# A change to a kernel

A Trainium2 kernel in raw Bass. Each change is traced through the code before it is run; then its result is given, and at the end why.

## The inputs

From the reference program:

~~~python
kernel_name = 'mk_seq_postln_d1_jaxref_r8_dfd1be'
_drawn_inputs = setup_inputs
def setup_inputs(seed: int=0):
    np.random.seed(seed)
    _w = jnp.asarray
    def _L0_attn_setup():
        import jax, jax.numpy as jnp
        import numpy as np
        EPS = 1e-06
        def _rmsnorm(x, w):
            ms = jnp.mean(jnp.square(x), axis=-1, keepdims=True)
            return x * jax.lax.rsqrt(ms + EPS) * w
        key = jax.random.key(seed)
        k1, k2, k3 = jax.random.split(key, 3)
        B, T, D = (4, 512, 128)
        d_inner = D
        x = jax.random.normal(k1, (B, T, D), dtype=jnp.float32)
        w_norm = jnp.ones((D,), dtype=jnp.float32)
        W_in = jax.random.normal(k2, (D, 3 * d_inner), dtype=jnp.float32) / np.sqrt(D)
        lambda_log = jnp.full((d_inner,), -0.5, dtype=jnp.float32)
        W_out = jax.random.normal(k3, (d_inner, D), dtype=jnp.float32) / np.sqrt(d_inner)
        return {'x': x, 'w_norm': w_norm, 'W_in': W_in, 'lambda_log': lambda_log, 'W_out': W_out}
    _L0_attn_in = _L0_attn_setup()
    def _L0_ffn_setup():
        import jax, jax.numpy as jnp
        import numpy as np
        HIDDEN = 128
        INTER = 256
        NUM_EXPERTS = 8
        TOPK = 2
        STD = 0.02
        key = jax.random.key(seed)
        k1, k2, k3, k4 = jax.random.split(key, 4)
        return {'hidden_states': jax.random.normal(k1, (1, 256, HIDDEN), dtype=jnp.float32), 'w1': jax.random.normal(k2, (NUM_EXPERTS, 2 * INTER, HIDDEN), dtype=jnp.float32) * STD, 'w2': jax.random.normal(k3, (NUM_EXPERTS, HIDDEN, INTER), dtype=jnp.float32) * STD, 'router_w': jax.random.normal(k4, (NUM_EXPERTS, HIDDEN), dtype=jnp.float32) * STD}
    _L0_ffn_in = _L0_ffn_setup()
    _d = {'L0_attn_x': _L0_attn_in['x'], 'L0_attn_w_norm': _L0_attn_in['w_norm'], 'L0_attn_W_in': _L0_attn_in['W_in'], 'L0_attn_lambda_log': _L0_attn_in['lambda_log'], 'L0_attn_W_out': _L0_attn_in['W_out'], 'L0_ffn_w1': _L0_ffn_in['w1'], 'L0_ffn_w2': _L0_ffn_in['w2'], 'L0_ffn_router_w': _L0_ffn_in['router_w']}
    _x0 = _d['L0_attn_x']
    _d['L0_attn_x'] = jax.random.normal(jax.random.fold_in(jax.random.key(seed), 1), (8, 1024, 128), dtype=_x0.dtype)
    del _x0
    return _d
def setup_inputs(seed=0):
    import zlib
    import numpy as np
    out = dict(_drawn_inputs(seed))
    spreads = {'L0_attn_w_norm': (1.0, 0.6), 'L0_attn_lambda_log': (-0.5, 0.6)}
    factors = {'L0_ffn_w1': 8.0, 'L0_ffn_w2': 8.0, 'L0_ffn_router_w': 8.0}
    for name, (base, spread) in spreads.items():
        noise = np.random.default_rng([zlib.crc32(name.encode()), seed]).standard_normal(out[name].shape)
        drawn = base * np.exp(spread * noise) if base else spread * noise
        out[name] = jnp.asarray(drawn.astype(out[name].dtype))
    for name, factor in factors.items():
        out[name] = (out[name] * factor).astype(out[name].dtype)
    return out
~~~

## The kernel

This version passes the check below. Parts that the changes do not touch are left out, as marked.

~~~python
import concourse.bass as bass
from concourse import mybir
from contextlib import ExitStack
F32 = mybir.dt.float32
BF16 = mybir.dt.bfloat16
I32 = mybir.dt.int32
ALU = mybir.AluOpType
ACT = mybir.ActivationFunctionType
AX = mybir.AxisListType
P = 128
D = 128
E = 8
INTER = 256
SEQ = 1024
GROUP = 512
TPG = GROUP // P
SEQ_GROUPS = SEQ // GROUP
CHUNK_SEQS = (1, 2, 2, 2, 1)
CHUNKS = len(CHUNK_SEQS)
GROUPS = [SEQ_GROUPS * q for q in CHUNK_SEQS]
TILES = [TPG * g for g in GROUPS]
BLOCKS = [2 * t + E - 1 for t in TILES]
FIRST_GROUP = [sum(GROUPS[:c]) for c in range(CHUNKS + 1)]
FIRST_BLOCK = [sum(BLOCKS[:c]) for c in range(CHUNKS + 1)]
ALL_BLOCKS = FIRST_BLOCK[CHUNKS]
MAX_GROUPS, MAX_TILES, MAX_BLOCKS = max(GROUPS), max(TILES), max(BLOCKS)
ROWS_RING = 4
GATHER_RING = 8
W_STRIDE = 2 * INTER + 2 * D
W_TURNS = 12
RESULTS_AFTER = GATHER_RING + 4
HOTS = 4
HOT_RING = 8
RMS_EPS = 1e-6
LN_EPS = 1e-5
LOWEST = -3.0e38
RSQRT_MAGIC = float(0x5F3759DF)
def mixer_parts(c):
    groups, parts = GROUPS[c], []
    hot_ticks = 2 * TILES[c] // HOTS
    hots = -4 - hot_ticks
    parts += [(-3, "token_lists", 0), (-4, "block_experts", 0), (-5, "exps", 0)]
    parts += [(hots + q, "hots", q) for q in range(hot_ticks)]
    parts += [(hots + 1 + q, "hot_sums", q) for q in range(hot_ticks)]
    parts += [(hots - 4, "rank", 0), (hots - 2, "slots", 0), (hots - 1, "slots", 1)]
    parts += [(hots - 7, "pick", 0), (hots - 6, "pick", 1)]
    logits = hots - 7 - groups
    for g in range(groups):
        parts += [(logits - 3 + g, "x1", g), (logits - 1 + g, "turn_x1", g), (logits + g, "logits", g)]
    parts += [(logits - 5, "x1_stats", 0), (logits - 4, "x1_stats", 1)]
    recur = logits - 7 - 3 * groups
    for g in range(groups):
        at = recur + 3 * g
        parts += [(at, "recur", g), (at + 1, "scan", g), (at + 3, "mix", g), (at + 4, "residual", g)]
        if g % SEQ_GROUPS == 0:
            parts += [(at - 2, "gelu", g)]
        first = recur - 8 + 3 * g
        parts += [(first - 3, "normalise", g), (first - 1, "turn_x", g)]
        parts += [(first + k, "project", (g, k)) for k in range(3)]
    parts += [(recur - 13, "rms", 0), (recur - 12, "rms", 1)]
    parts += [(recur - 13 - groups + g, "squares", g) for g in range(groups)]
    return parts
def combine_parts(c):
    parts = [(9, "weights", 0)]
    for g in range(GROUPS[c]):
        at = 14 + 8 * g
        parts += [(at, "first", g), (at + 1, "second", g), (at + 2, "out_bn", g), (at + 6, "out", g)]
    parts = [p for p in parts if p[1] != "out"]
    parts += [(at + 3, "out_stats", 0), (at + 4, "out_stats", 1)]
    parts += [(at + 5 + g, "out", g) for g in range(GROUPS[c])]
    return parts
def schedule():
    ticks = {}
    for c in reversed(range(CHUNKS)):
        for t, name, arg in mixer_parts(c):
            ticks.setdefault(FIRST_BLOCK[c] + t, []).append((name, c, arg))
    free = 0
    for c in range(CHUNKS):
        parts = sorted(combine_parts(c), key=lambda part: part[0])
        base = max(FIRST_BLOCK[c + 1], free - parts[0][0])
        for t, name, arg in parts:
            ticks.setdefault(base + t, []).append((name, c, arg))
        free = base + parts[-1][0] + 1
    first = min(ticks)
    for q in range(W_TURNS):
        ticks[-W_TURNS - 16 + q].append(("turn_weights", 0, q))
    return first, max(ticks) + 1, ticks
FIRST_TICK, END_TICK, SCHEDULE = schedule()
BANK_T_USES = [part for t in range(FIRST_TICK, END_TICK) for part in SCHEDULE.get(t, ())
               if part[0] in ("turn_x", "turn_x1", "mix")]
TURNS = [part for part in BANK_T_USES if part[0] != "mix"]
def run_parts(tick, work):
    for name, c, arg in SCHEDULE.get(tick, ()):
        if name in work:
            work[name](c, arg)
def run_blocks(tick, lags):
    for lag, work in lags:
        n = tick - lag
        if 0 <= n < ALL_BLOCKS:
            c = max(c for c in range(CHUNKS) if FIRST_BLOCK[c] <= n)
            work(c, n - FIRST_BLOCK[c], n)
def moe_layer(nc, x, w_norm, w_in, lambda_log, w_out, w1, w2, router_w, out):
    x_rows = x.rearrange("b t d -> (b t) d")
    out_rows = out.rearrange("b t d -> (b t) d")
    def group_view(rows, g):
        r0 = g * GROUP
        return rows[r0:r0 + GROUP, :].rearrange("(p j) d -> p (j d)", j=TPG)
    x1_dram = [nc.dram_tensor(f"x1_rows_{c}", [GROUP * GROUPS[c], D], F32, kind="Internal").ap() for c in range(CHUNKS)]
    slot_dram = [nc.dram_tensor(f"slot_rows_{c}", [BLOCKS[c] * P, D], F32, kind="Internal").ap()
                 for c in range(CHUNKS)]
    with ExitStack() as ctx:
        def sb(name, shape, dt=F32):
            return ctx.enter_context(nc.sbuf_tensor(name, shape, dt))
        def bank(name):
            return ctx.enter_context(nc.psum_tensor(name, [P, 512], F32))
        def sem(name):
            return ctx.enter_context(nc.semaphore(name))
        w_in_raw = sb("w_in_raw", [P, 3 * D])
        w_in_sb = sb("w_in_sb", [P, 3 * D])
        w_out_sb = sb("w_out_sb", [P, D])
        w_norm_sb = sb("w_norm_sb", [P, 1])
        lam_log = sb("lam_log", [P, 1])
        lam = sb("lam", [P, 1])
        w_out_raw = sb("w_out_raw", [P, D])
        router_t = sb("router_t", [P, E])
        w_t = sb("w_t", [P, E * W_STRIDE])
        ident = sb("ident", [P, P])
        before = sb("before", [P, P], BF16)
        ones = sb("ones", [P, P], BF16)
        lane_iota = sb("lane_iota", [P, P])
        block_iota = sb("block_iota", [P, MAX_BLOCKS])
        token_f = sb("token_f", [P, MAX_TILES])
        first_key = sb("first_key", [P, MAX_TILES, E])
        block_no = sb("block_no", [P, MAX_BLOCKS, E])
        x_in = sb("x_in", [P, 2, MAX_TILES, D])
        square_junk = sb("square_junk", [P, MAX_TILES, D])
        sumsq = sb("sumsq", [P, MAX_TILES])
        rms_inv = sb("rms_inv", [P, MAX_TILES])
        nr_half, nr_tmp = ([sb(f"{name}_{k}", [P, MAX_TILES]) for k in range(3)] for name in ("nr_half", "nr_tmp"))
        nr_int = [sb(f"nr_int_{k}", [P, MAX_TILES], I32) for k in range(3)]
        x_norm = sb("x_norm", [P, 2, GROUP])
        x_norm_t = sb("x_norm_t", [P, 2, GROUP])
        tanh_a = sb("tanh_a", [P, MAX_GROUPS, GROUP])
        tanh_r = sb("tanh_r", [P, MAX_GROUPS, GROUP])
        value = sb("value", [P, SEQ_GROUPS, GROUP])
        gelu_v = sb("gelu_v", [P, SEQ_GROUPS, GROUP])
        gate_a = sb("gate_a", [P, GROUP])
        u1 = sb("u1", [P, GROUP])
        u2 = sb("u2", [P, GROUP])
        state = sb("state", [P, 2, GROUP])
        z = sb("z", [P, MAX_TILES, D])
        stats = sb("stats", [P, MAX_TILES, 6])
        mean = [sb(f"mean_{k}", [P, MAX_TILES]) for k in range(2)]
        mean_diff = [sb(f"mean_diff_{k}", [P, MAX_TILES]) for k in range(2)]
        var = [sb(f"var_{k}", [P, MAX_TILES]) for k in range(2)]
        rstd = sb("rstd", [P, MAX_TILES])
        neg_mean_rstd = sb("neg_mean_rstd", [P, MAX_TILES])
        x1 = [sb(f"x1_{k}", [P, MAX_TILES, D]) for k in range(3)]
        x1_t = sb("x1_t", [P, 2, GROUP])
        logits = sb("logits", [P, MAX_TILES, E])
        top1 = sb("top1", [P, MAX_TILES])
        top2 = sb("top2", [P, MAX_TILES])
        top_gap = [sb(f"top_gap_{k}", [P, MAX_TILES]) for k in range(2)]
        route_a = sb("route_a", [P, MAX_TILES, E])
        route_b = sb("route_b", [P, MAX_TILES])
        pick = sb("pick", [P, 2, MAX_TILES, E])
        picked = {tiles: sb(f"picked_{tiles}", [P, tiles + 1, E], BF16) for tiles in sorted(set(TILES))}
        shifted = [sb(f"shifted_{k}", [P, MAX_TILES, E]) for k in range(2)]
        exp_logits = [sb(f"exp_logits_{k}", [P, MAX_TILES, E]) for k in range(3)]
        exp_gap = [sb(f"exp_gap_{k}", [P, MAX_TILES]) for k in range(3)]
        exp_sum = sb("exp_sum", [P, MAX_TILES])
        weight = sb("weight", [P, 2, MAX_TILES])
        count_i = sb("count_i", [P, E], I32)
# ... lines 174 to 223 left out
        gates_ready = sem("gates_ready")
        gelu_ready = sem("gelu_ready")
        state_ready = sem("state_ready")
# ... lines 227 to 261 left out
        def fills(ring, k, blocks):
            return (blocks - k + ring - 1) // ring
        def og_fills(c, g):
            return 16 * 2 * TPG * sum(g < GROUPS[h] for h in range(c))
        def project_bank(c, k):
            return (ps_p, ps_h[0], ps_h[1])[k] if c == 0 else ps_p
        def w_bank(q):
            return (ps_y, ps_u)[q % 2]
        block = ctx.enter_context(nc.Block())
        @block.sync
        def _(sp):
            def load_x(c):
                if c >= 2:
                    sp.wait_ge(z_ready, FIRST_GROUP[c - 1])
                for g in range(GROUPS[c]):
                    sp.dma_start(x_in[:, c % 2, g * TPG:(g + 1) * TPG, :].rearrange("p j d -> p (j d)"),
                                 group_view(x_rows, FIRST_GROUP[c] + g)).then_inc(x_loaded[c], 16)
            def next_x(c, g):
                if g == GROUPS[c] - 1 and c + 2 < CHUNKS:
                    load_x(c + 2)
            def store_x1(c, g):
                sp.wait_ge(x1_ready, FIRST_GROUP[c] + g + 1)
                sp.dma_start(group_view(x1_dram[c], g),
                             x1[c % 3][:, g * TPG:(g + 1) * TPG, :].rearrange("p j d -> p (j d)")
                             ).then_inc(x1_stored[c], 16)
            def store_block(c, b, n):
                sp.wait_ge(rows_ready, n + 1)
                sp.dma_start(slot_dram[c][b * P:(b + 1) * P, :], rows_out[:, n % ROWS_RING, :]
                             ).then_inc(rows_stored[n % ROWS_RING], 16)
            def store_out(c, g):
                sp.wait_ge(fin_ready, FIRST_GROUP[c] + g + 1)
                sp.dma_start(group_view(out_rows, FIRST_GROUP[c] + g),
                             fin[:, g * TPG:(g + 1) * TPG, :].rearrange("p j d -> p (j d)")
                             ).then_inc(out_stored[c], 16)
# ... lines 296 to 306 left out
            for t in range(FIRST_TICK, END_TICK):
                run_blocks(t, ((3, store_block),))
                run_parts(t, {"residual": next_x, "x1": store_x1, "out": store_out})
            for c in range(CHUNKS):
                sp.wait_ge(out_stored[c], 16 * GROUPS[c])
        @block.gpsimd
        def _(gp):
# ... lines 314 to 328 left out
            nc.gpsimd.iota(token_f[:].rearrange("p (g j) -> p g j", j=TPG),
                           pattern=[[GROUP, MAX_GROUPS], [1, TPG]], base=0, channel_multiplier=TPG,
                           **small).then_inc(consts_ready, 1)
            nc.gpsimd.iota(first_key[:], pattern=[[0, MAX_TILES], [-1, E]], base=E, channel_multiplier=0,
                           **small).then_inc(consts_ready, 1)
            nc.gpsimd.iota(block_no[:], pattern=[[1, MAX_BLOCKS], [0, E]], base=0, channel_multiplier=0,
                           **small).then_inc(consts_ready, 1)
            def gather_block(c, b, n):
                if b == 0:
                    gp.wait_ge(x1_stored[c], 16 * GROUPS[c])
                    gp.wait_ge(tokens_known, c + 1)
                if n >= GATHER_RING:
                    gp.wait_ge(xg_turned, n - GATHER_RING + 1)
                gp.indirect_dma_start(xg[n % GATHER_RING][:], None, x1_dram[c],
                                      bass.IndirectOffsetOnAxis(ap=token_of[c % 2][:, b:b + 1], axis=0)
                                      ).then_inc(xg_ready[n % GATHER_RING], 16)
            def gather_result(c, m):
                k, i = m % 2, m // 2
                if m == 0:
                    for place in range(ROWS_RING):
                        gp.wait_ge(rows_stored[place], 16 * fills(ROWS_RING, place, FIRST_BLOCK[c + 1]))
                if c >= 1 and m % (2 * TPG) == 0:
                    gp.wait_ge(s_done, FIRST_GROUP[c - 1] + min(m // (2 * TPG) + 1, GROUPS[c - 1]))
                gp.indirect_dma_start(og[:, k, i, :], None, slot_dram[c],
                                      bass.IndirectOffsetOnAxis(ap=slot_i[c % 3][:, k, i:i + 1], axis=0)
                                      ).then_inc(og_ready[i // TPG], 16)
            results = [(c, m) for c in range(CHUNKS) for m in range(2 * TILES[c])]
            for c in range(CHUNKS):
                for b in range(BLOCKS[c]):
                    n = FIRST_BLOCK[c] + b
                    gather_block(c, b, n)
                    if results and n >= FIRST_BLOCK[results[0][0] + 1] + RESULTS_AFTER:
                        gather_result(*results.pop(0))
            for c, m in results:
                gather_result(c, m)
        PE = mybir.EngineType.PE
        CONSTS = 9 + len(picked)
        @block.tensor
        def _(pe):
            pe.wait_ge(consts_ready, CONSTS)
            pe.wait_ge(w_ready, 16 * 5)
            def free_bank_t(part):
                at = BANK_T_USES.index(part)
                if at and BANK_T_USES[at - 1][0] == "mix":
                    pe.wait_ge(z_ready, sum(use[0] == "mix" for use in BANK_T_USES[:at]))
                elif at:
                    pe.wait_ge(turn_copied, sum(use[0] != "mix" for use in BANK_T_USES[:at]))
            def turn_x(c, g):
                n = FIRST_GROUP[c] + g
                pe.wait_ge(xn_ready, n + 1)
                free_bank_t(("turn_x", c, g))
                t = ps_t[:].rearrange("p (q j) -> p j q", j=TPG)
                for j in range(TPG):
                    last = nc.tensor.transpose(t[:, j, :], x_norm[:, n % 2, j * D:(j + 1) * D], ident[:])
                last.then_inc(turned, 1)
            def project(c, g_k):
                g, k = g_k
                n = FIRST_GROUP[c] + g
                m = 3 * n + k
                if k == 0:
                    pe.wait_ge(turn_copied, TURNS.index(("turn_x", c, g)) + 1)
                if c >= 1:
                    pe.wait_ge(gates_ready, m)
                elif m >= 3:
                    pe.wait_ge(gates_ready, m - 2)
                nc.tensor.matmul(project_bank(c, k)[:], w_in_sb[:, k * D:(k + 1) * D], x_norm_t[:, n % 2, :],
                                 start=True, stop=True).then_inc(proj_ready, 1)
            def mix(c, g):
                n = FIRST_GROUP[c] + g
                pe.wait_ge(state_ready, n + 1)
                free_bank_t(("mix", c, g))
                st = state[:, n % 2, :].rearrange("p (q j) -> p j q", j=TPG)
                for j in range(TPG):
                    last = nc.tensor.matmul(ps_t[:, j * D:(j + 1) * D], st[:, j, :], w_out_sb[:],
                                            start=True, stop=True)
                last.then_inc(mixed, 1)
            def turn_x1(c, g):
                pe.wait_ge(x1_ready, FIRST_GROUP[c] + g + 1)
                free_bank_t(("turn_x1", c, g))
                for j in range(TPG):
                    last = nc.tensor.transpose(ps_t[:, j * P:(j + 1) * P], x1[c % 3][:, g * TPG + j, :], ident[:])
                last.then_inc(turned, 1)
            def logits_of(c, g):
                n = FIRST_GROUP[c] + g
                pe.wait_ge(turn_copied, TURNS.index(("turn_x1", c, g)) + 1)
                if c >= 1 and g == 0:
                    pe.wait_ge(tokens_known, c)
                for j in range(TPG):
                    last = nc.tensor.matmul(ps_logits[:, g * TPG + j, :], x1_t[:, n % 2, j * P:(j + 1) * P],
                                            router_t[:], start=True, stop=True)
                last.then_inc(logits_done, 1)
            def rank(c, _):
                tiles, picks = TILES[c], picked[TILES[c]]
                pe.wait_ge(logits_read, c + 1)
                pe.wait_ge(picked_ready, c + 1)
                nc.tensor.matmul(ps_rank[:, 0:tiles + 1, :], before[:], picks[:], start=True, stop=False)
                for i in range(tiles):
                    rest = tiles - i
                    last = nc.tensor.matmul(ps_rank[:, i + 1:tiles + 1, :], ones[:],
                                            picks[:, i:i + 1, :].to_broadcast([P, rest, E]),
                                            start=False, stop=(i == tiles - 1))
                last.then_inc(rank_ready, 1)
            def hot_sums(c, q):
                if q == 0:
                    pe.wait_ge(rank_read, c + 1)
                for m in range(q * HOTS, (q + 1) * HOTS):
                    n = 2 * FIRST_GROUP[c] * TPG + m
                    pe.wait_ge(hot_ready, n + 1)
                    nc.tensor.matmul(ps_token[:, 0:BLOCKS[c]], lane_hot[:, n % HOT_RING, :],
                                     block_hot[:, n % HOT_RING, 0:BLOCKS[c]],
                                     start=(m == 0), stop=(m == 2 * TILES[c] - 1)).then_inc(hot_used, 1)
            def turn_weights(_, q):
                if q == 0:
                    pe.wait_ge(experts_in, 32)
                if q >= 2:
                    pe.wait_ge(w_t_ready, q - 1)
                for j in range(4):
                    m = 4 * q + j
                    raw = w1_raw[:, m, :] if m < 4 * E else w2_raw[:, m - 4 * E, :]
                    last = nc.tensor.transpose(w_bank(q)[:, j * P:(j + 1) * P], raw, ident[:])
                last.then_inc(w_turned, 1)
            weights_at = {}
            def up(c, b, n):
                if b == 0:
                    pe.wait_ge(experts_known, c + 1)
                if n == 0:
                    pe.wait_ge(w_t_ready, W_TURNS)
                weights_at[n] = nc.values_load(w_at[c % 2][0:1, b:b + 1], engines=(PE,), min_val=0,
                                               max_val=(E - 1) * W_STRIDE,
                                               skip_runtime_bounds_check_because="the expert is capped at E - 1")
                pe.wait_ge(xg_t_ready, n + 1)
                nc.tensor.matmul(ps_h[n % 2][:], xg_t[:, n % 2, :], w_t[:, bass.ds(weights_at[n], 2 * INTER)],
                                 start=True, stop=True).then_inc(h_ready, 1)
            def turn_rows(c, b, n):
                pe.wait_ge(xg_ready[n % GATHER_RING], 16 * (n // GATHER_RING + 1))
                if b == 0 and n >= 1:
                    pe.wait_ge(xg_t_ready, n)
                nc.tensor.transpose(ps_x[:, 0:P], xg[n % GATHER_RING][:], ident[:]).then_inc(xg_turned, 1)
            def down(c, b, n):
                pe.wait_ge(y_t_ready, n + 1)
                at = weights_at.pop(n)
                for j in range(2):
                    last = nc.tensor.matmul(ps_u[:, 0:D], y_t[:, n % 2, j * P:(j + 1) * P],
                                            w_t[:, bass.ds(at + (2 * INTER + j * D), D)],
                                            start=(j == 0), stop=(j == 1))
                last.then_inc(u_ready, 1)
            def turn_y(c, b, n):
                pe.wait_ge(y_ready, n + 1)
                for j in range(2):
                    last = nc.tensor.transpose(ps_y[:, j * P:(j + 1) * P], y[:, n % 2, j * P:(j + 1) * P], ident[:])
                last.then_inc(y_turned, 1)
# ... lines 480 to 485 left out
        def _(act):
            act.wait_ge(w_ready, 16 * 5)
            nc.scalar.activation(lam[:], lam_log[:], ACT.Sigmoid).then_inc(lam_ready, 1)
            def squares(c, g):
                act.wait_ge(x_loaded[c], 16 * GROUPS[c])
                if c >= 1 and g == 0:
                    act.wait_ge(xn_ready, FIRST_GROUP[c - 1] + 1)
                for i in range(g * TPG, (g + 1) * TPG):
                    last = nc.scalar.activation(square_junk[:, i, :], x_in[:, c % 2, i, :], ACT.Square,
                                                accum_out=sumsq[:, i:i + 1])
                last.then_inc(sumsq_ready, 1)
            def copy_xn(c, g):
                n = FIRST_GROUP[c] + g
                act.wait_ge(turned, TURNS.index(("turn_x", c, g)) + 1)
                if n >= 2:
                    act.wait_ge(proj_ready, 3 * (n - 1))
                nc.scalar.copy(x_norm_t[:, n % 2, :], ps_t[:]).then_inc(turn_copied, 1)
            def gates(c, g_k):
                g, k = g_k
                n = FIRST_GROUP[c] + g
                act.wait_ge(proj_ready, 3 * n + k + 1)
                if k < 2:
                    if n >= MAX_GROUPS:
                        act.wait_ge(state_ready, n - MAX_GROUPS + 1)
                    nc.scalar.activation((tanh_a, tanh_r)[k][:, n % MAX_GROUPS, :], project_bank(c, k)[:], ACT.Tanh,
                                         scale=0.5).then_inc(gates_ready, 1)
                else:
                    if n >= SEQ_GROUPS:
                        act.wait_ge(gelu_ready, n // SEQ_GROUPS)
                    nc.scalar.copy(value[:, n % SEQ_GROUPS, :], project_bank(c, k)[:]).then_inc(gates_ready, 1)
            def gelu(c, g):
                n = FIRST_GROUP[c] + g
                act.wait_ge(gates_ready, 3 * (n + SEQ_GROUPS))
                if n >= 1:
                    act.wait_ge(state_ready, n)
                nc.scalar.activation(gelu_v[:].rearrange("p a b -> p (a b)"),
                                     value[:].rearrange("p a b -> p (a b)"), ACT.Gelu).then_inc(gelu_ready, 1)
            def x1_of(c, g):
                act.wait_ge(x1_stats, c + 1)
                if c >= 3 and g == 0:
                    act.wait_ge(x1_stored[c - 3], 16 * GROUPS[c - 3])
                    act.wait_ge(s_done, FIRST_GROUP[c - 2])
                for i in range(g * TPG, (g + 1) * TPG):
                    last = nc.scalar.activation(x1[c % 3][:, i, :], z[:, i, :], ACT.Identity,
                                                bias=neg_mean_rstd[:, i:i + 1], scale=rstd[:, i:i + 1])
                last.then_inc(x1_ready, 1)
            def copy_x1(c, g):
                n = FIRST_GROUP[c] + g
                act.wait_ge(turned, TURNS.index(("turn_x1", c, g)) + 1)
                if n >= 2:
                    act.wait_ge(logits_done, n - 1)
                nc.scalar.copy(x1_t[:, n % 2, :], ps_t[:]).then_inc(turn_copied, 1)
            def exps(c, _):
                tiles = TILES[c]
                act.wait_ge(shifted_ready, c + 1)
                nc.scalar.activation(exp_logits[c % 3][:, 0:tiles, :], shifted[c % 2][:, 0:tiles, :], ACT.Exp)
                nc.scalar.activation(exp_gap[c % 3][:, 0:tiles], top_gap[c % 2][:, 0:tiles], ACT.Exp
                                     ).then_inc(exps_ready, 1)
            def copy_weights(_, q):
                w_v = w_t[:].rearrange("p (e n) -> p e n", n=W_STRIDE)
                act.wait_ge(w_turned, q + 1)
                if q < E:
                    nc.scalar.copy(w_v[:, q, 0:2 * INTER], w_bank(q)[:]).then_inc(w_t_ready, 1)
                else:
                    m = 2 * (q - E)
                    nc.scalar.copy(w_v[:, m:m + 2, 2 * INTER:W_STRIDE],
                                   w_bank(q)[:].rearrange("p (e k) -> p e k", e=2)).then_inc(w_t_ready, 1)
            def copy_rows(c, b, n):
                act.wait_ge(xg_turned, n + 1)
                nc.scalar.copy(xg_t[:, n % 2, :], ps_x[:, 0:P]).then_inc(xg_t_ready, 1)
            def gate(c, b, n):
                act.wait_ge(h_ready, n + 1)
                nc.scalar.activation(silu[:, n % 2, :], ps_h[n % 2][:, 0:INTER], ACT.Silu).then_inc(silu_ready, 1)
            def copy_y(c, b, n):
                act.wait_ge(y_turned, n + 1)
                nc.scalar.copy(y_t[:, n % 2, :], ps_y[:, 0:INTER]).then_inc(y_t_ready, 1)
            def copy_out(c, b, n):
                act.wait_ge(u_ready, n + 1)
                if n >= ROWS_RING:
                    act.wait_ge(rows_stored[n % ROWS_RING], 16 * (n // ROWS_RING))
                nc.scalar.copy(rows_out[:, n % ROWS_RING, :], ps_u[:, 0:D]).then_inc(rows_ready, 1)
            def out_of(c, g):
                act.wait_ge(out_stats, c + 1)
                if c >= 1 and g == 0:
                    act.wait_ge(out_stored[c - 1], 16 * GROUPS[c - 1])
                for i in range(g * TPG, (g + 1) * TPG):
                    last = nc.scalar.activation(fin[:, i, :], s[:, i, :], ACT.Identity,
                                                bias=out_shift[:, i:i + 1], scale=out_rstd[:, i:i + 1])
                last.then_inc(fin_ready, 1)
            for t in range(FIRST_TICK, END_TICK):
                run_blocks(t, ((1, gate), (0, copy_rows), (3, copy_out), (2, copy_y)))
                run_parts(t, {"squares": squares, "turn_x": copy_xn, "project": gates, "gelu": gelu,
                              "x1": x1_of, "turn_x1": copy_x1, "exps": exps, "turn_weights": copy_weights,
                              "out": out_of})
        @block.vector
        def _(dve):
            steps = [0]
            def mark(ins):
                ins.then_inc(dve_step, 1)
                steps[0] += 1
            def after_marks():
                dve.wait_ge(dve_step, steps[0])
            def link(ins):
                mark(ins)
                after_marks()
            def root_seed(k, dst, src, eps, scale):
                half, whole = nr_half[k][:, 0:dst.shape[1]], nr_int[k][:, 0:dst.shape[1]]
                link(nc.vector.tensor_scalar(half, src, scale, eps, ALU.mult, ALU.add))
                link(nc.vector.tensor_scalar(whole, half.bitcast(I32), 1, None, ALU.arith_shift_right))
                mark(nc.vector.tensor_scalar(dst.bitcast(I32), whole, -1.0, RSQRT_MAGIC, ALU.mult, ALU.add))
                mark(nc.vector.tensor_scalar(half, half, -0.5, None, ALU.mult))
            def root_steps(k, dst, count):
                half, tmp = nr_half[k][:, 0:dst.shape[1]], nr_tmp[k][:, 0:dst.shape[1]]
                after_marks()
                for _ in range(count):
                    link(nc.vector.tensor_tensor(tmp, dst, dst, ALU.mult))
                    link(nc.vector.tensor_tensor(tmp, tmp, half, ALU.mult))
                    link(nc.vector.scalar_tensor_tensor(dst, tmp, 1.5, dst, ALU.add, ALU.mult))
            def variances(k, stats, rstd):
                tiles = rstd.shape[1]
                sum2, diff, v = mean[k][:, 0:tiles], mean_diff[k][:, 0:tiles], var[k][:, 0:tiles]
                after_marks()
                mark(nc.vector.tensor_tensor(sum2, stats[:, 0:tiles, 1], stats[:, 0:tiles, 4], ALU.add))
                mark(nc.vector.tensor_tensor(diff, stats[:, 0:tiles, 1], stats[:, 0:tiles, 4], ALU.subtract))
                mark(nc.vector.tensor_tensor(v, stats[:, 0:tiles, 2], stats[:, 0:tiles, 5], ALU.add))
                after_marks()
                link(nc.vector.tensor_tensor(diff, diff, diff, ALU.mult))
                link(nc.vector.scalar_tensor_tensor(v, diff, D / 4.0, v, ALU.mult, ALU.add))
                root_seed(k + 1, rstd, v, LN_EPS, 1.0 / D)
            def deviations(k, rstd, shift):
                root_steps(k + 1, rstd, 3)
                return nc.vector.scalar_tensor_tensor(shift, mean[k][:, 0:rstd.shape[1]], -0.5, rstd,
                                                      ALU.mult, ALU.mult)
            def rms(c, half):
                inv = rms_inv[:, 0:TILES[c]]
                if half == 0:
                    dve.wait_ge(sumsq_ready, FIRST_GROUP[c + 1])
                    if c >= 1:
                        dve.wait_ge(xn_ready, FIRST_GROUP[c])
                    root_seed(0, inv, sumsq[:, 0:TILES[c]], RMS_EPS, 1.0 / D)
                else:
                    root_steps(0, inv, 3)
            def normalise(c, g):
                n = FIRST_GROUP[c] + g
                if n >= 2:
                    dve.wait_ge(turned, TURNS.index(turn_of_x[n - 2]) + 1)
                tiles = slice(g * TPG, (g + 1) * TPG)
                nc.vector.tensor_tensor(x_norm[:, n % 2, :].rearrange("p (j d) -> p j d", j=TPG),
                                        x_in[:, c % 2, tiles, :],
                                        rms_inv[:, tiles].rearrange("p (j o) -> p j o", o=1).to_broadcast([P, TPG, D]),
                                        ALU.mult).then_inc(xn_ready, 1)
            def recur(c, g):
                n = FIRST_GROUP[c] + g
                dve.wait_ge(gelu_ready, n // SEQ_GROUPS + 1)
                if n >= 1:
                    dve.wait_ge(state_ready, n)
                a = tanh_a[:, n % MAX_GROUPS, :]
                mark(nc.vector.tensor_scalar(gate_a[:], a, 0.5, 0.5, ALU.mult, ALU.add))
                mark(nc.vector.scalar_tensor_tensor(u1[:], a, -1.0, gelu_v[:, n % SEQ_GROUPS, :], ALU.add, ALU.mult))
            def scan(c, g):
                n = FIRST_GROUP[c] + g
                after_marks()
                link(nc.vector.scalar_tensor_tensor(u2[:], tanh_r[:, n % MAX_GROUPS, :], 1.0, u1[:],
                                                    ALU.add, ALU.mult))
                if n >= 2:
                    dve.wait_ge(mixed, n - 1)
                first = state[:, (n - 1) % 2, GROUP - 1:GROUP] if g % SEQ_GROUPS else 0.0
                nc.vector.tensor_tensor_scan(state[:, n % 2, :], gate_a[:], u2[:], first, ALU.mult, ALU.add
                                             ).then_inc(state_ready, 1)
            def residual(c, g):
                n = FIRST_GROUP[c] + g
                dve.wait_ge(mixed, n + 1)
                if c >= 1 and g == 0:
                    dve.wait_ge(x1_ready, FIRST_GROUP[c])
                tiles = slice(g * TPG, (g + 1) * TPG)
                nc.vector.scalar_tensor_tensor(z[:, tiles, :].rearrange("p j d -> p (j d)"),
                                               x_in[:, c % 2, tiles, :].rearrange("p j d -> p (j d)"), 2.0,
                                               ps_t[:], ALU.mult, ALU.add).then_inc(z_ready, 1)
                dve.wait_ge(z_ready, n + 1)
                for i in range(g * TPG, (g + 1) * TPG):
                    mark(nc.vector.bn_stats(stats[:, i, :], z[:, i, :]))
            def x1_statistics(c, half):
                tiles = TILES[c]
                if half == 0:
                    variances(0, stats, rstd[:, 0:tiles])
                else:
                    deviations(0, rstd[:, 0:tiles], neg_mean_rstd[:, 0:tiles]).then_inc(x1_stats, 1)
            def over_experts(v):
                return v.rearrange("p (i o) -> p i o", o=1).to_broadcast([P, v.shape[1], E])
            def pick_top(c, k, top):
                tiles = TILES[c]
                a, b, key = route_a[:, 0:tiles, :], route_b[:, 0:tiles], first_key[:, 0:tiles, :]
                link(nc.vector.tensor_reduce(top, logits[:, 0:tiles, :], AX.X, ALU.max))
                link(nc.vector.tensor_tensor(a, logits[:, 0:tiles, :], over_experts(top), ALU.is_equal))
                link(nc.vector.tensor_tensor(a, a, key, ALU.mult))
                link(nc.vector.tensor_reduce(b, a, AX.X, ALU.max))
                link(nc.vector.tensor_tensor(pick[:, k, 0:tiles, :], key, over_experts(b), ALU.is_equal))
            def pick_experts(c, k):
                tiles = TILES[c]
                values = logits[:, 0:tiles, :]
                if k == 0:
                    dve.wait_ge(logits_done, FIRST_GROUP[c + 1])
                    nc.vector.tensor_copy(values, ps_logits[:, 0:tiles, :]).then_inc(logits_read, 1)
                    dve.wait_ge(logits_read, c + 1)
                    pick_top(c, 0, top1[:, 0:tiles])
                    mark(nc.vector.tensor_tensor(shifted[c % 2][:, 0:tiles, :], values, over_experts(top1[:, 0:tiles]),
                                                 ALU.subtract))
                    after_marks()
                    link(nc.vector.scalar_tensor_tensor(values, pick[:, 0, 0:tiles, :], LOWEST, values,
                                                        ALU.mult, ALU.add))
                else:
                    pick_top(c, 1, top2[:, 0:tiles])
                    nc.vector.tensor_tensor(picked[tiles][:, 0:tiles, :], pick[:, 0, 0:tiles, :],
                                            pick[:, 1, 0:tiles, :], ALU.add).then_inc(picked_ready, 1)
                    nc.vector.tensor_tensor(top_gap[c % 2][:, 0:tiles], top2[:, 0:tiles], top1[:, 0:tiles],
                                            ALU.subtract).then_inc(shifted_ready, 1)
            def slots_of(c, half):
                tiles = TILES[c]
                base = route_a[:, 0:tiles, :]
                if half == 0:
                    dve.wait_ge(rank_ready, c + 1)
                    link(nc.vector.tensor_scalar(count_i[:], ps_rank[:, tiles, :], float(P - 1), None, ALU.add))
                    link(nc.vector.tensor_scalar(count_i[:], count_i[:], 7, None, ALU.arith_shift_right))
                    link(nc.vector.tensor_copy(blocks_of[:], count_i[:]))
# ... lines 710 to 712 left out
                    nc.vector.tensor_tensor(base, ps_rank[:, 0:tiles, :],
                                            slot_base[:].rearrange("p (o e) -> p o e", o=1).to_broadcast([P, tiles, E]),
                                            ALU.add).then_inc(rank_read, 1)
                else:
                    dve.wait_ge(rank_read, c + 1)
                    for k in range(2):
                        mark(nc.vector.tensor_tensor(pick[:, k, 0:tiles, :], pick[:, k, 0:tiles, :], base, ALU.mult))
# ... lines 720 to 730 left out
            def hots(c, q):
                if q == 0:
                    after_marks()
                for m in range(q * HOTS, (q + 1) * HOTS):
                    k, i = m // TILES[c], m % TILES[c]
                    n = 2 * FIRST_GROUP[c] * TPG + m
                    if n >= HOT_RING:
                        dve.wait_ge(hot_used, n - HOT_RING + 1)
                    nc.vector.tensor_scalar(lane_hot[:, n % HOT_RING, :], lane_iota[:], slot_lane[:, k, i:i + 1], None,
                                            ALU.is_equal)
                    nc.vector.tensor_scalar(block_hot[:, n % HOT_RING, 0:BLOCKS[c]], block_iota[:, 0:BLOCKS[c]],
                                            slot_block[:, k, i:i + 1], token_f[:, i:i + 1],
                                            ALU.is_equal, ALU.mult).then_inc(hot_ready, 1)
            def block_experts(c, _):
                blocks = BLOCKS[c]
                link(nc.vector.tensor_tensor(ended[:, 0:blocks, :], block_no[:, 0:blocks, :],
                                             block_end[:].rearrange("p (o e) -> p o e", o=1)
                                             .to_broadcast([P, blocks, E]), ALU.is_ge))
                link(nc.vector.tensor_reduce(expert_f[:, 0:blocks], ended[:, 0:blocks, :], AX.X, ALU.add))
                link(nc.vector.tensor_scalar(expert_f[:, 0:blocks], expert_f[:, 0:blocks], float(E - 1), None, ALU.min))
                nc.vector.tensor_scalar(w_at[c % 2][:, 0:blocks], expert_f[:, 0:blocks], float(W_STRIDE), None,
                                        ALU.mult).then_inc(experts_known, 1)
            def token_lists(c, _):
                dve.wait_ge(hot_used, 2 * FIRST_GROUP[c + 1] * TPG)
                if c >= 2:
                    for place in range(GATHER_RING):
                        dve.wait_ge(xg_ready[place], 16 * fills(GATHER_RING, place, FIRST_BLOCK[c - 1]))
                nc.vector.tensor_copy(token_of[c % 2][:, 0:BLOCKS[c]], ps_token[:, 0:BLOCKS[c]]
                                      ).then_inc(tokens_known, 1)
            def product(c, b, n):
                dve.wait_ge(silu_ready, n + 1)
                nc.vector.tensor_tensor(y[:, n % 2, :], silu[:, n % 2, :], ps_h[n % 2][:, INTER:2 * INTER],
                                        ALU.mult).then_inc(y_ready, 1)
            def weights(c, _):
                tiles = TILES[c]
                dve.wait_ge(exps_ready, c + 1)
                link(nc.vector.tensor_reduce(exp_sum[:, 0:tiles], exp_logits[c % 3][:, 0:tiles, :], AX.X, ALU.add))
                link(nc.vector.reciprocal(weight[:, 0, 0:tiles], exp_sum[:, 0:tiles]))
                link(nc.vector.tensor_tensor(weight[:, 1, 0:tiles], weight[:, 0, 0:tiles], exp_gap[c % 3][:, 0:tiles],
                                             ALU.mult))
            def combine_first(c, g):
                dve.wait_ge(og_ready[g], og_fills(c + 1, g))
                if c >= 1 and g == 0:
                    dve.wait_ge(fin_ready, FIRST_GROUP[c])
                for i in range(g * TPG, (g + 1) * TPG):
                    mark(nc.vector.scalar_tensor_tensor(s[:, i, :], og[:, 0, i, :], weight[:, 0, i:i + 1],
                                                        x1[c % 3][:, i, :], ALU.mult, ALU.add))
            def combine_second(c, g):
                after_marks()
                for i in range(g * TPG, (g + 1) * TPG):
                    last = nc.vector.scalar_tensor_tensor(s[:, i, :], og[:, 1, i, :], weight[:, 1, i:i + 1],
                                                          s[:, i, :], ALU.mult, ALU.add)
                last.then_inc(s_done, 1)
            def out_bn_stats(c, g):
                dve.wait_ge(s_done, FIRST_GROUP[c] + g + 1)
                for i in range(g * TPG, (g + 1) * TPG):
                    mark(nc.vector.bn_stats(out_bn[:, i, :], s[:, i, :]))
            def out_statistics(c, half):
                tiles = TILES[c]
                if half == 0:
                    variances(1, out_bn, out_rstd[:, 0:tiles])
                else:
                    deviations(1, out_rstd[:, 0:tiles], out_shift[:, 0:tiles]).then_inc(out_stats, 1)
            turn_of_x = [part for part in TURNS if part[0] == "turn_x"]
            dve.wait_ge(w_ready, 16 * 5)
            dve.wait_ge(consts_ready, CONSTS)
            dve.wait_ge(lam_ready, 1)
            mark(nc.vector.tensor_scalar(w_in_sb[:], w_in_raw[:], w_norm_sb[:], None, ALU.mult))
            mark(nc.vector.tensor_scalar(w_out_sb[:], w_out_raw[:], lam[:], -0.25, ALU.mult, ALU.mult))
# ... lines 800 to 807 left out
_INS = ["L0_attn_x", "L0_attn_w_norm", "L0_attn_W_in", "L0_attn_lambda_log", "L0_attn_W_out",
        "L0_ffn_w1", "L0_ffn_w2", "L0_ffn_router_w"]
def kernel(**inputs):
# ... lines 811 to 816 left out
    for name in _INS:
        a = _np.ascontiguousarray(inputs[name])
        arrays[f"in_{name}"] = a
        args.append(nc.dram_tensor(f"in_{name}", a.shape, _mybir.dt.from_np(a.dtype), kind="ExternalInput").ap())
    out = nc.dram_tensor("out", (8, 1024, 128), _mybir.dt.from_np(_np.dtype("float32")), kind="ExternalOutput").ap()
# ... lines 822 to 825 left out
~~~

## The check

Each version is built for the chip and then run in the instruction-level simulator with its race detector on. The run must end, and the outputs must be finite and agree with the reference within bounds. A version can fail by a data race, a semaphore race, a deadlock, NaN or inf, wrong values, a read of memory that it has not written, or a refusal by the build. The simulator fills memory that was never written with NaN and refuses most reads of bytes that still belong to an earlier tile. The race detector takes semaphore waits and drains, with what follows from them, as order. Queue order serves between TensorE's matmuls and transposes, except in the row-tile case below; on another engine it does not order a compute instruction's write after an earlier compute instruction's read, whatever the distance. It also counts as data races, when nothing orders them, two engines on one PSUM bank and 32-partition quadrant, reads included; two matmuls from different row tiles of one tiling mode into one bank and quadrant; and two Pool instructions in which different Q7 cores both read or both write the same 16 partitions, the cores being counted from each operand's start partition. A wait on an engine's compute instruction covers its earlier compute instructions. Most reads of SBUF or PSUM bytes last written under another tensor's name are refused, padding included.

## Change 1, to the kernel above

~~~diff
--- before.py
+++ after.py
@@ -49,21 +49,21 @@
         parts += [(logits - 3 + g, "x1", g), (logits - 1 + g, "turn_x1", g), (logits + g, "logits", g)]
     parts += [(logits - 5, "x1_stats", 0), (logits - 4, "x1_stats", 1)]
     recur = logits - 7 - 3 * groups
+    parts += [(recur - 2, "gelu", 0)]
     for g in range(groups):
         at = recur + 3 * g
         parts += [(at, "recur", g), (at + 1, "scan", g), (at + 3, "mix", g), (at + 4, "residual", g)]
-        if g % SEQ_GROUPS == 0:
-            parts += [(at - 2, "gelu", g)]
-        first = recur - 8 + 3 * g
+        first = recur - 2 + 3 * (g - groups)
         parts += [(first - 3, "normalise", g), (first - 1, "turn_x", g)]
         parts += [(first + k, "project", (g, k)) for k in range(3)]
-    parts += [(recur - 13, "rms", 0), (recur - 12, "rms", 1)]
-    parts += [(recur - 13 - groups + g, "squares", g) for g in range(groups)]
+    rms = recur - 7 - 3 * groups
+    parts += [(rms, "rms", 0), (rms + 1, "rms", 1)]
+    parts += [(rms - groups + g, "squares", g) for g in range(groups)]
     return parts
 def combine_parts(c):
     parts = [(9, "weights", 0)]
     for g in range(GROUPS[c]):
-        at = 14 + 8 * g
+        at = 14 + 7 * g
         parts += [(at, "first", g), (at + 1, "second", g), (at + 2, "out_bn", g), (at + 6, "out", g)]
     parts = [p for p in parts if p[1] != "out"]
     parts += [(at + 3, "out_stats", 0), (at + 4, "out_stats", 1)]
@@ -142,8 +142,7 @@
         x_norm_t = sb("x_norm_t", [P, 2, GROUP])
         tanh_a = sb("tanh_a", [P, MAX_GROUPS, GROUP])
         tanh_r = sb("tanh_r", [P, MAX_GROUPS, GROUP])
-        value = sb("value", [P, SEQ_GROUPS, GROUP])
-        gelu_v = sb("gelu_v", [P, SEQ_GROUPS, GROUP])
+        value = sb("value", [P, MAX_GROUPS, GROUP])
         gate_a = sb("gate_a", [P, GROUP])
         u1 = sb("u1", [P, GROUP])
         u2 = sb("u2", [P, GROUP])
@@ -355,10 +354,14 @@
             results = [(c, m) for c in range(CHUNKS) for m in range(2 * TILES[c])]
             for c in range(CHUNKS):
                 for b in range(BLOCKS[c]):
-                    n = FIRST_BLOCK[c] + b
-                    gather_block(c, b, n)
-                    if results and n >= FIRST_BLOCK[results[0][0] + 1] + RESULTS_AFTER:
-                        gather_result(*results.pop(0))
+                    gather_block(c, b, FIRST_BLOCK[c] + b)
+                    if c >= 1 and b >= RESULTS_AFTER:
+                        places = BLOCKS[c] - RESULTS_AFTER
+                        due = -(-2 * TILES[c - 1] * (b - RESULTS_AFTER + 1) // places)
+                        if c == CHUNKS - 1:
+                            due = min(due, b - RESULTS_AFTER + 1)
+                        while results[0][0] == c - 1 and results[0][1] < due:
+                            gather_result(*results.pop(0))
             for c, m in results:
                 gather_result(c, m)
         PE = mybir.EngineType.PE
@@ -510,16 +513,18 @@
                     nc.scalar.activation((tanh_a, tanh_r)[k][:, n % MAX_GROUPS, :], project_bank(c, k)[:], ACT.Tanh,
                                          scale=0.5).then_inc(gates_ready, 1)
                 else:
-                    if n >= SEQ_GROUPS:
-                        act.wait_ge(gelu_ready, n // SEQ_GROUPS)
-                    nc.scalar.copy(value[:, n % SEQ_GROUPS, :], project_bank(c, k)[:]).then_inc(gates_ready, 1)
-            def gelu(c, g):
-                n = FIRST_GROUP[c] + g
-                act.wait_ge(gates_ready, 3 * (n + SEQ_GROUPS))
-                if n >= 1:
-                    act.wait_ge(state_ready, n)
-                nc.scalar.activation(gelu_v[:].rearrange("p a b -> p (a b)"),
-                                     value[:].rearrange("p a b -> p (a b)"), ACT.Gelu).then_inc(gelu_ready, 1)
+                    if n >= MAX_GROUPS:
+                        act.wait_ge(state_ready, n - MAX_GROUPS + 1)
+                    nc.scalar.copy(value[:, n % MAX_GROUPS, :], project_bank(c, k)[:]).then_inc(gates_ready, 1)
+            def gelu(c, _):
+                act.wait_ge(gates_ready, 3 * FIRST_GROUP[c + 1])
+                n = FIRST_GROUP[c]
+                while n < FIRST_GROUP[c + 1]:
+                    place = n % MAX_GROUPS
+                    count = min(FIRST_GROUP[c + 1] - n, MAX_GROUPS - place)
+                    v = value[:, place:place + count, :].rearrange("p a b -> p (a b)")
+                    nc.scalar.activation(v, v, ACT.Gelu).then_inc(gelu_ready, count)
+                    n += count
             def x1_of(c, g):
                 act.wait_ge(x1_stats, c + 1)
                 if c >= 3 and g == 0:
@@ -636,12 +641,12 @@
                                         ALU.mult).then_inc(xn_ready, 1)
             def recur(c, g):
                 n = FIRST_GROUP[c] + g
-                dve.wait_ge(gelu_ready, n // SEQ_GROUPS + 1)
+                dve.wait_ge(gelu_ready, n + 1)
                 if n >= 1:
                     dve.wait_ge(state_ready, n)
                 a = tanh_a[:, n % MAX_GROUPS, :]
                 mark(nc.vector.tensor_scalar(gate_a[:], a, 0.5, 0.5, ALU.mult, ALU.add))
-                mark(nc.vector.scalar_tensor_tensor(u1[:], a, -1.0, gelu_v[:, n % SEQ_GROUPS, :], ALU.add, ALU.mult))
+                mark(nc.vector.scalar_tensor_tensor(u1[:], a, -1.0, value[:, n % MAX_GROUPS, :], ALU.add, ALU.mult))
             def scan(c, g):
                 n = FIRST_GROUP[c] + g
                 after_marks()
~~~

### Trace

1. The hunks, in order.
   - `mixer_parts`: one `gelu` per chunk at `recur - 2`. `first` becomes `recur - 2 + 3 * (g - groups)`. `rms` and `squares` move to `recur - 7 - 3 * groups` and the ticks before it. This touches every wait that ties these parts together.
   - `combine_parts`: spacing 8 becomes 7 (`s`, `og`, `out_bn`, `fin`).
   - Buffers: `value` grows to MAX_GROUPS places and `gelu_v` goes.
   - Pool: `gather_result` calls are paced by `due`.
   - ACT: `gates` k=2 waits on `state_ready`; `gelu` works in place on `value` and increments `gelu_ready` by `count`.
   - DVE: `recur` waits for `gelu_ready >= n + 1` and reads `value[:, n % MAX_GROUPS, :]`.

2. Constants. GROUPS = [2,4,4,4,2], TILES = [8,16,16,16,8], BLOCKS = [23,39,39,39,23]. FIRST_GROUP = [0,2,6,10,14,16], FIRST_BLOCK = [0,23,62,101,140,163].
   - For a 2-group chunk hot_ticks=4, hots=-8, logits=-17, recur=-30, first=-38,-35, rms=-43.
   - For a 4-group chunk hot_ticks=8, hots=-12, logits=-23, recur=-42, first=-56,-53,-50,-47, rms=-61.

3. Absolute ticks.
   - Chunk 0: squares -45,-44; rms -43,-42; normalise -41,-38; turn_x -39,-36; project -38..-33; gelu -32; scans -29,-26; mix -27,-24; residual -26,-23.
   - Chunk 1 (+23): squares -42..-39; rms -38,-37; normalise -36,-33,-30,-27; turn_x -34,-31,-28,-25; project -33..-22; gelu -21; scans -18,-15,-12,-9.
   - Chunk 2 (+62): squares -3..0; rms 1,2; project 6..17; gelu 18; scans 21..30.
   - `turn_weights` indexes ticks -28..-17 directly, and each of those has a mixer part, so no key is missing.

4. Question: can ACT's earlier `squares(1, 0)` at tick -42 block the start? It waits `xn_ready >= FIRST_GROUP[0] + 1` = 1. That comes from `normalise(0, 0)` on DVE at tick -41. DVE before that needs `sumsq_ready >= 2`, given by ACT at ticks -45 and -44, and nothing later from ACT. The wait is met.

5. Question: does `rms(1, 0)`, now at tick -38 (it was 23 - 42 - 13 = -32), still find its waits met? Its code for half 0 is `dve.wait_ge(sumsq_ready, FIRST_GROUP[c + 1])`, here 6, then `if c >= 1: dve.wait_ge(xn_ready, FIRST_GROUP[c])`, here 2.
   - The first is reachable: ACT does 2 + 4 squares by tick -39.
   - The second needs both `normalise(0, 0)` and `normalise(0, 1)`. These are the only increments up to 2, since `xn_ready` is incremented only in `normalise`, on DVE.
   - `normalise(0, 1)` sits at first - 3 = -35 - 3 = -38, the same tick.

6. Order within tick -38 on DVE. `schedule()` fills `for c in reversed(range(CHUNKS))`, so chunk 1's parts enter `ticks[-38]` before chunk 0's. `run_parts` walks `for name, c, arg in SCHEDULE.get(tick, ())` in that list order and calls what is in `work`. The list holds `("rms", 1, 0)` ahead of `("normalise", 0, 1)`, whatever the order of the dict's keys. DVE thus puts the wait for `xn_ready >= 2` in its stream before the instruction that brings the count from 1 to 2. One engine's stream is in order, so the wait never ends. DVE's closing loop is in the left-out lines 800 to 807. The SP and ACT loops call `run_parts` once per tick, and only a separate earlier call holding `normalise` would change this order.

7. What stands behind it. PE reaches `turn_x(0, 1)` at -36, waits `xn_ready >= 2` and stops. ACT stops in `copy_xn(0, 1)` on `turned`. No other engine increments `xn_ready`, so nothing releases DVE. In the earlier schedule the wait at -32 came six ticks after `normalise(0, 1)`. For chunks 2 to 4 the predecessor's normalises are long past (chunk 2: rms at 1 against -27; chunk 4: rms at 97), so only the 0-to-1 pair collides.

8. `value` reuse. The copy for n=4 goes to place 0 and waits `state_ready >= 1`; scan 0 follows `recur(0, 0)`'s read of place 0 on DVE, and `scan` waits on that mark through `after_marks()`. For n=5 it waits for 2, scan tick -26 against project tick -24. For n=6..9 the waits 3..6 are met by tick -9. The old `gelu_v` waits go with the buffer. In place, `gelu` waits `gates_ready >= 3 * FIRST_GROUP[c + 1]`, which covers the copies it reads.

9. `gelu` wrap. For chunk 1, n=2: place=2, count=2; then n=4: place=0, count=2, so `gelu_ready` goes 2, 4, 6. `recur` at n=2 waits 3 and passes at 4, after places 2 and 3; n=4 waits 5, passes at 6. The pattern repeats for chunks 2 and 3, and chunk 4 starts at n=14, place 2, count 2. No wrong place is read. Space: `value` rises by 4096 bytes per partition and `gelu_v` gives back 4096, net nothing.

10. Bank ps_t. The uses by tick are turn_x -39,-36,-34,-31,-28; mix -27; turn_x -25; mix -24; turn_x1 -18,-17; mix -16 and on. No turn shares a tick with a mix, and the residual at -26 frees the bank before turn_x at -25. `free_bank_t` counts from the same list, so the counts follow.

11. Pool pacing. c=1: places = 39 - 12 = 27, due = ceil(16k/27), reaching 16 at k=27. c=2 and 3: ceil(32k/27), reaching 32. c=4: min with k gives 11, and the final loop takes the rest. `results` always holds chunk 4 during the loop, so `results[0]` exists. The first result at b=12 waits for chunk rows stored well before. The combine spacing of 7 keeps first, second and out_bn in distinct ticks, and `og_ready` waits are unchanged.

12. Weighing. The remaining rearrangements hold. The finding of steps 5 and 6 follows from counts and list order and depends on no timing: DVE waits at tick -38 for its own later instruction. It would be met near the start, before any output. The one reservation is the unseen DVE loop. The forecast is that the run hangs.

Verdict before the run: it deadlocks (chance of passing: 6 in 100).

### Result

The version deadlocked.

~~~text
DeadlockException: Deadlock detected!
simulate(): machine quiescent with 19 timeline(s) still parked — deadlock:
  core 0 I-1577: parked on SemWait { wait: SyncWait { sync_type: semaphore, id: 111, ant_name: Some("xn_ready"), wait_mode: sem_ge_imm, wait_value: Some(2), wait_reg: None }, receive_overhead_ns: 12 }
  core 0 I-492: parked on SemWait { wait: SyncWait { sync_type: semaphore, id: 122, ant_name: Some("x1_stored_0"), wait_mode: sem_ge_imm, wait_value: Some(32), wait_reg: None }, receive_overhead_ns: 8 }
  core 0 I-66: parked on SemWait { wait: SyncWait { sync_type: semaphore, id: 119, ant_name: Some("z_ready"), wait_mode: sem_ge_imm, wait_value: Some(2), wait_reg: None }, receive_overhead_ns: 0 }
  core 0 I-7227: parked on SemWait { wait: SyncWait { sync_type: semaphore, id: 112, ant_name: Some("turned"), wait_mode: sem_ge_imm, wait_value: Some(2), wait_reg: None }, receive_overhead_ns: 8 }
  core 0 I-9215: parked on SemWait { wait: SyncWait { sync_type: semaphore, id: 111, ant_name: Some("xn_ready"), wait_mode: sem_ge_imm, wait_value: Some(2), wait_reg: None }, receive_overhead_ns: 7 }
[cut]
~~~

## Trying a fix

Steps 5 and 6: `xn_ready` parks at 2 on `rms(1, 0)` before `normalise(0, 1)`. The same slip recurs at tick -33: `project(1, (0, 0))` wants six gates before `project(0, (1, 2))`. `due` also places chunk 0's sixteenth gather behind block 60, beyond tick 44's `combine_first`. Chunk 0 must start earlier.

~~~diff
--- before.py
+++ after.py
@@ -54,8 +54,8 @@
         at = recur + 3 * g
         parts += [(at, "recur", g), (at + 1, "scan", g), (at + 3, "mix", g), (at + 4, "residual", g)]
-        first = recur - 2 + 3 * (g - groups)
+        first = recur - 2 - (c == 0) + 3 * (g - groups)
         parts += [(first - 3, "normalise", g), (first - 1, "turn_x", g)]
         parts += [(first + k, "project", (g, k)) for k in range(3)]
-    rms = recur - 7 - 3 * groups
+    rms = recur - 7 - (c == 0) - 3 * groups
     parts += [(rms, "rms", 0), (rms + 1, "rms", 1)]
     parts += [(rms - groups + g, "squares", g) for g in range(groups)]
@@ -358,5 +358,6 @@
                     if c >= 1 and b >= RESULTS_AFTER:
                         places = BLOCKS[c] - RESULTS_AFTER
-                        due = -(-2 * TILES[c - 1] * (b - RESULTS_AFTER + 1) // places)
+                        due = max(b - RESULTS_AFTER + 1,
+                                  -(-2 * TILES[c - 1] * (b - RESULTS_AFTER + 1) // places))
                         if c == CHUNKS - 1:
                             due = min(due, b - RESULTS_AFTER + 1)
~~~

Chunk 0 now normalises at -42 and -39 and projects at -39 to -34, clear of chunk 1's -38 and -33; no turn joins a mix tick. Its sixteenth result follows block 50, whose gather needs block 42 turned, before tick 44. Other chunks keep their pacing and no buffer grows. The risk is a left-out loop order or a wait on `slot_i` that rests on the old ticks. A pass is likely. Chance of passing: 82 in 100.

The patched version passed the check.

The run confirms that the three edits together pass; no run tested one alone, and the version was not run on a chip. The patch cures the parked wait: both of chunk 0's ticks now precede chunk 1's. The `project` tie and `due` faults rest on counting. "Chunk 0 must start earlier" is stronger than anything shown: it is one choice. Moving only chunk 1's projects one tick later would not do, since the last would then share tick -21 with `gelu(1, 0)`, which is listed first and waits for its gate. Given up: the even spread of chunk 0's results, and one tick of its late start.

## Why change 1 failed

A wait placed ahead of its only remaining increment in one in-order stream never ends. The rule comes from the code's counts; the Trainium skill's hang-debugging page lists unsatisfiable waits as a cause of hangs, so a chip would hang too. Before the change `recur - 13` and `recur - 8` kept chunk 1's parts behind chunk 0's. The pacing rule is the same across engines: a gather that a combine needs may not queue behind blocks that need later products.

The trace in hindsight. Steps 5 and 6 decided it, with the tick -38 tie and the reversed fill. Step 6 rested on the DVE loop in left-out lines; the parked waits support that reading.

Step 12's "The remaining rearrangements hold" is false by the printed lines. Step 3 prints chunk 0's projects up to -33 and chunk 1's from -33, yet no step follows that tie. PE would meet `project(1, (0, 0))` first, waiting for `gates_ready` >= 6, whose sixth increment needs `project(0, (1, 2))` behind it. PE's loop is in left-out lines, but the printed ACT loop closes the same circle: `gates(1, (0, 0))` comes first at tick -33 and waits for `proj_ready` >= 7, which needs `project(1, (0, 0))` and so the gate of `gates(0, (1, 2))` behind it.

Step 11's "reaching 16 at k=27" is late by one: ceil(16 * 26 / 27) is already 16. Even so the last of chunk 0's results follows `gather_block` for n = 60, which needs `xg_turned` >= 53, while `combine_first(0, 1)` holds DVE at tick 44. Step 11 never compared the two.

The first run stopped before either could show. The patched version's pass bears out the in-place `value` and its wrap in steps 8 and 9, and shows no fault in the combine spacing of 7 with the mended pacing.

To carry over. When a change moves parts in a tick schedule, compute the absolute ticks of adjacent chunks, and at each tie use the list order to check that no engine waits on a count that its own later part must supply. Chunks of unequal size, such as the two-group chunk 0 before the four-group chunk 1 here, need their own sum. Do this for every kind of part after the first fault is found, and for queues paced by block number against the tick that consumes them.
